# A change to a kernel

A Trainium2 kernel in raw Bass. Each change is traced through the code before it is run; then its result is given, and at the end why.

## The inputs

From the reference program:

~~~python
kernel_name = 'mk_seq_preln_d2_jaxref_r8_5fc204'
~~~

The reference program's inputs, by name, type and shape:

~~~text
L0_attn_x: float32 [16, 512, 128]
L0_attn_in_proj_w: bfloat16 [512, 128]
L0_attn_out_proj_w: bfloat16 [128, 256]
L0_attn_conv_w: bfloat16 [256, 1, 4]
L0_attn_conv_b: bfloat16 [256]
L0_attn_dt_proj_w: bfloat16 [256, 64]
L0_attn_dt_proj_b: bfloat16 [256]
L0_attn_x_proj_w: bfloat16 [96, 256]
L0_attn_A_log: bfloat16 [256, 16]
L0_attn_D_skip: bfloat16 [256]
L0_ffn_Wg: float32 [128, 8]
L0_ffn_bg: float32 [8]
L0_ffn_W1: float32 [8, 128, 128]
L0_ffn_b1: float32 [8, 128]
L0_ffn_W2: float32 [8, 128, 128]
L0_ffn_b2: float32 [8, 128]
L1_attn_gamma: float32 [128]
L1_attn_w_qkv: float32 [128, 3072]
L1_attn_w_out: float32 [1024, 128]
L1_ffn_Wr: float32 [48, 128]
L1_ffn_W1: float32 [48, 4, 128, 128]
L1_ffn_b1: float32 [48, 4, 128]
L1_ffn_W2: float32 [48, 4, 128, 32]
L1_ffn_b2: float32 [48, 4, 32]
~~~

## The kernel

This version passes the check below. Parts that the changes do not touch are left out, as marked.

~~~python
from contextlib import ExitStack
import numpy as np
import concourse.bass as bass
from concourse import mybir
F32 = mybir.dt.float32
F32R = mybir.dt.float32r
BF16 = mybir.dt.bfloat16
I32 = mybir.dt.int32
U32 = mybir.dt.uint32
I16 = mybir.dt.int16
U16 = mybir.dt.uint16
ALU = mybir.AluOpType
ACT = mybir.ActivationFunctionType
AX = mybir.AxisListType
P = 128
SEQ = 512
BATCH = 16
TPB = SEQ // P
NTILE = BATCH * TPB
TOKENS = BATCH * SEQ
EPS = 1e-5
TAPS = 4
NST = 16
# ... lines 24 to 32 left out
SEG = 4
# ... lines 34 to 36 left out
def constants(nc, ctx, prefix, specs, cst):
    tiles = {name: ctx.enter_context(nc.sbuf_tensor(prefix + name, shape, dt)) for name, shape, dt, _ in specs}
    loads = [(tiles[name][tuple([slice(None)] * len(shape))], cst[key]) for name, shape, dt, key in specs]
    return tiles, loads
ATTENTION_CONSTANTS = (
    ("w_q", [P, HEADS * DH], F32, "w_q"), ("w_k", [P, HEADS * DH], F32, "w_k"), ("w_v", [P, HEADS * DH], F32, "w_v"),
    ("w_o", [P, HEADS * DH // P, P], F32, "w_o"), ("gamma", [P, 1], F32, "gamma"), ("w_r", [P, NE1], F32, "w_r"),
    ("ident", [P, P], F32, "ident_f"))
CHOICE_CONSTANTS = (
    ("ident", [P, P], F32, "ident_f"),
# ... lines 47 to 55 left out
    ("b1", [P, NE1, SEG], F32, "e_b1"),
    ("b2", [P, NE1], F32, "e_b2"))
def mamba_and_experts(nc, c, cst, x_all, decay_home, hc_home, NB):
    x_dram = c["x"].rearrange("(t p) d -> p t d", p=P)
    with ExitStack() as ctx:
        def sb(name, shape, dt):
            return ctx.enter_context(nc.sbuf_tensor("a_" + name, shape, dt))
        def pb(name, shape, dt=F32):
            return ctx.enter_context(nc.psum_tensor("a_" + name, shape, dt))
        def sem(name):
            return ctx.enter_context(nc.semaphore("a_" + name))
        w_in = sb("w_in", [P, 4, P], BF16)
        w_out = sb("w_out", [P, 2, P], BF16)
        w_xp = sb("w_xp", [P, 2, P], BF16)
        w_dt = sb("w_dt", [P, 2, P], BF16)
        conv_w = sb("conv_w", [P, 2, TAPS], BF16)
        conv_b = sb("conv_b", [P, 2], BF16)
        dt_b = sb("dt_b", [P, 2], BF16)
        skip = sb("skip", [P, 2], BF16)
        a_log = sb("a_log", [P, 2, NST], BF16)
        pick_b = sb("pick_b", [P, NST, P], BF16)
        pick_e = sb("pick_e", [P, NE0, P], BF16)
        ident_b = sb("ident_b", [P, P], BF16)
        ident_f = sb("ident_f", [P, P], F32)
        w_gate = sb("w_gate", [P, NE0], F32)
        b_gate = sb("b_gate", [P, NE0], F32)
        w1 = sb("w1", [P, NE0, P], F32)
        b1 = sb("b1", [P, NE0], F32)
        w2 = sb("w2", [P, NE0, P], F32)
        b2 = sb("b2", [P, P], F32)
        rank8 = sb("rank8", [P, NE0], F32)
        scal = sb("scal", [P, 2 * TAPS + 6], F32)
        a_neg = sb("a_neg", [P, 2, NST], F32)
        a_exp = sb("a_exp", [P, 2, NST], F32)
# ... lines 90 to 95 stand in the diff
        mix_stats = sb("mix_stats", [P, TPB, 6], F32)
        mix_moments = sb("mix_moments", [P, TPB, 2], F32)
        mix_rstd = sb("mix_rstd", [P, TPB], F32)
        var_eps = sb("var_eps", [P, TPB], F32)
        centred = sb("centred", [P, TPB, P], F32)
        xn = sb("xn", [P, TPB, P], BF16)
        xn_t = sb("xn_t", [P, SEQ], BF16)
        x_pad = sb("x_pad", [P, 2, TAPS - 1 + SEQ], BF16)
# ... lines 104 to 112 left out
        dt_raw = sb("dt_raw", [P, 2, SEQ], BF16)
        dt_v = sb("dt_v", [P, 2, SEQ], BF16)
        ex = sb("ex", [P, 2, SEQ], F32)
        ln1 = sb("ln1", [P, 2, SEQ], F32)
        ser = sb("ser", [P, 2, SEQ], F32)
        lp = sb("lp", [P, 2, SEQ], BF16)
        delta = sb("delta", [P, 2, 2, SEQ], BF16)
        du = sb("du", [P, 2, 2, SEQ], F32)
# ... lines 121 to 141 left out
        turn_bf = wide[:, 0, :].bitcast(BF16)
        up_bank = (wide[:, 0, :], s_ps[:, :])
        mixture = wide[:, 1, :]
        gate_in, gate_logit, gate_top, gate_rank, gate_one = (
# ... lines 146 to 151 stand in the diff
        sp_go = sem("sp_go")
        v_const = sem("v_const")
        norm_stats = sem("norm_stats")
        norm_sums = sem("norm_sums")
        norm_root = sem("norm_root")
        normed = sem("normed")
# ... lines 158 to 166 left out
        c_stored = sem("c_stored")
        c_loaded = tuple(sem("c_loaded%d" % k) for k in range(4))
        dted = sem("dted")
# ... lines 170 to 175 stand in the diff
        du_done = sem("du_done")
        b_made = sem("b_made")
        drove = sem("drove")
# ... lines 179 to 198 left out
        chose_t = sem("chose_t")
        choice_out = sem("choice_out")
        upped = sem("upped")
# ... lines 202 to 217 stand in the diff
                engine.wait_ge(semaphore, count)
        def wide_row(t):
            return t.unsqueeze(2).to_broadcast([P, TPB, P])
        def tiles(n):
            return x_all[:, bass.ds(n * TPB, TPB), :]
# ... lines 223 to 230 stand in the diff
                sp.wait_ge(proj_out, s + 1)
                sp.sem_inc(sp_go, 1)
                wait(sp, c_loaded[3], 16 * s)
                sp.sem_inc(sp_go, 1)
                sp.dma_start(bc_rows, proj[RANK + NST:RANK + 2 * NST, par, :]).then_inc(c_stored, 16)
                sp.wait_ge(c_stored, 16 * (s + 1))
                sp.sem_inc(sp_go, 1)
                for k in range(4):
                    wait(sp, hc_made, (s - 1) * NST + (k + 1) * CH)
                    sp.sem_inc(sp_go, 1)
                    sp.dma_start(c_row[:, k * CH:(k + 1) * CH, :],
                                 bc_rows[k * CH:(k + 1) * CH, :].partition_broadcast(P)).then_inc(c_loaded[k], 16)
            c_rows(0, 0)
            for dst, src in c["later"][0]:
                sp.dma_start(dst, src).then_inc(c["later"][1], 16)
            c_rows(1, 1)
            with sp.Fori(2, NB, 2) as s:
# ... lines 248 to 250 left out
        def _(pool):
            pool.memset(m_half[:, :], -0.5).then_inc(prepared, 1)
            pool.memset(eps_t[:, :], EPS).then_inc(prepared, 1)
# ... lines 254 to 260 stand in the diff
                pool.wait_ge(norm_root, 3 * s + 1)
                pool.tensor_tensor(rstd[:, :], var_eps[:, :], m_half[:, :], ALU.pow).then_inc(norm_root, 1)
                pool.tensor_tensor(centred[:, :, :], tiles(s), wide_row(moments[:, :, 0]),
                                   ALU.subtract).then_inc(norm_root, 1)
                pool.wait_ge(norm_root, 3 * s + 3)
# ... lines 266 to 276 stand in the diff
                pool.wait_ge(delta_done, s + 1)
                pool.wait_ge(u_done, s + 1)
                wait(pool, drove, (s - 1) * NST)
                pool.tensor_tensor(du[:, par, :, :], delta[:, par, :, :], u[:, :, :], ALU.mult).then_inc(du_done, 1)
            def gate(s):
                pool.wait_ge(sig_done, 2 * s + 2)
                wait(pool, yg_done, s)
                pool.tensor_tensor(gz[:, :, :], z[:, :, :], sig_z[:, :, :], ALU.mult).then_inc(gz_done, 1)
            def hcs(s, n):
# ... lines 286 to 289 left out
                pool.tensor_tensor(hc[:, n % 2, :, :], h[:, n % 4, :, :],
                                   c_row[:, n, :].unsqueeze(1).to_broadcast([P, 2, SEQ]),
                                   ALU.mult).then_inc(hc_made, 1)
            def gated(m):
# ... lines 294 to 296 left out
                pool.tensor_tensor(yg[:, :, :], yt[:, :, :], gz[:, :, :], ALU.mult).then_inc(yg_done, 1)
            def residual(m):
                pool.wait_ge(mix_out, m + 1)
                pool.tensor_tensor(tiles(m), tiles(m), mix[:, :, :], ALU.add).then_inc(x1_done, 1)
            def mix_normalise(m):
                pool.wait_ge(mix_sums, m + 1)
                pool.tensor_tensor(var_eps[:, :], mix_moments[:, :, 1], eps_t[:, :], ALU.add).then_inc(mix_root, 1)
                pool.wait_ge(mix_root, 3 * m + 1)
                pool.tensor_tensor(mix_rstd[:, :], var_eps[:, :], m_half[:, :], ALU.pow).then_inc(mix_root, 1)
                pool.tensor_tensor(centred[:, :, :], tiles(m), wide_row(mix_moments[:, :, 0]),
                                   ALU.subtract).then_inc(mix_root, 1)
                pool.wait_ge(mix_root, 3 * m + 3)
                wait(pool, xf_flipped, m)
                pool.tensor_tensor(xf[:, :, :], centred[:, :, :], wide_row(mix_rstd[:, :]),
                                   ALU.mult).then_inc(mix_normed, 1)
            def sequence(i, par, prep, post):
                for n in range(NST):
# ... lines 314 to 317 left out
                    if n == 1 and prep:
                        normalise(i + 1)
# ... lines 320 to 324 left out
                    if n == 4 and post:
                        mix_normalise(i - 1)
                    if prep:
# ... lines 328 to 337 stand in the diff
                sequence(i, 0, True, True)
                sequence(i + 1, 1, True, True)
            sequence(NB - 2, 0, True, True)
            sequence(NB - 1, 1, False, True)
            hcs(NB - 1, NST - 1)
            gated(NB - 1)
            residual(NB - 1)
# ... lines 345 to 353 stand in the diff
                act.activation(xn_t[:, :], turn_bf[:, 0:SEQ], ACT.Copy).then_inc(flip_out, 1)
            def x_copy(s):
                act.wait_ge(in_made, 3 * s + 1)
                act.activation(x_pad[:, :, TAPS - 1:], wide[:, :, :], ACT.Copy).then_inc(in_out, 1)
# ... lines 358 to 360 left out
            def conv_bias(s):
                act.wait_ge(in_out, 3 * s + 2)
                wait(act, u_done, s)
                for k in range(2):
                    ins = act.activation(xc[:, k, :], conv[:, k, :], ACT.Identity, bias=scal[:, 8 + k:9 + k])
# ... lines 366 to 370 left out
            def sigmoid_x(s):
                act.wait_ge(xc_done, s + 1)
                wait(act, u_done, s)
                act.activation(sig_x[:, :, :], xc[:, :, :], ACT.Sigmoid).then_inc(sig_done, 1)
            def sigmoid_z(s):
                act.wait_ge(in_out, 3 * s + 3)
                act.activation(sig_z[:, :, :], z[:, :, :], ACT.Sigmoid).then_inc(sig_done, 1)
# ... lines 378 to 382 left out
            def dt_copy(s):
                act.wait_ge(dted, s + 1)
                wait(act, delta_done, s)
                act.activation(dt_raw[:, :, :], wide[:, :, :], ACT.Copy).then_inc(dt_out, 1)
            def dt_bias(s):
                act.wait_ge(dt_out, s + 1)
                for k in range(2):
                    ins = act.activation(dt_v[:, k, :], dt_raw[:, k, :], ACT.Identity, bias=scal[:, 10 + k:11 + k])
                ins.then_inc(dt_v_done, 1)
            def soft_exp(s):
# ... lines 393 to 407 stand in the diff
                if n == 0:
                    act.wait_ge(delta_done, s + 1)
                wait(act, scanned, s * NST + n - 3)
                act.activation(decay[:, n % 4, 0, :], delta[:, par, 0, :], ACT.Exp, scale=a_neg[:, 0, n:n + 1])
                act.activation(decay[:, n % 4, 1, 1:], delta[:, par, 1, 1:], ACT.Exp,
                               scale=a_neg[:, 1, n:n + 1]).then_inc(decayed, 1)
# ... lines 414 to 417 left out
            def skip_part(s):
                act.wait_ge(u_done, s + 1)
                wait(act, yt_done, s)
                for k in range(2):
                    ins = act.activation(ud[:, k, :], u[:, k, :], ACT.Copy, scale=scal[:, 12 + k:13 + k])
# ... lines 423 to 436 left out
            def gelus(m, *experts):
                for e in experts:
                    act.wait_ge(upped, m * NE0 + e + 1)
                    wait(act, downed, m * NE0 + e - 1)
                    act.activation(act_h[:, e % 2, :], up_bank[e % 2], ACT.Gelu, bias=b1[:, e:e + 1]).then_inc(gelued, 1)
            def sequence(i, par, prep, post, tail):
                for n in range(NST):
# ... lines 444 to 468 left out
                    if prep:
                        norm_flip(i + 1) if n == 2 else None
                        conv_bias(i + 1) if n == 4 else None
                        dt_bias(i + 1) if n == 8 else None
# ... lines 473 to 481 stand in the diff
            conv_bias(0)
            z_copy(0)
# ... lines 484 to 494 stand in the diff
            sequence(1, 1, True, True, False)
            with nc.Fori(2, NB - 2, 2, engines=(mybir.EngineType.Activation,), hint_back_edge=True) as i:
                sequence(i, 0, True, True, True)
# ... lines 498 to 502 left out
            mix_copy(NB - 1)
            xf_copy(NB - 1)
            choice_copies(NB - 1)
# ... lines 506 to 522 stand in the diff
                for t in range(TPB):
                    ins = dve.bn_stats(stats[:, t, :], tiles(s)[:, t, :])
                ins.then_inc(norm_stats, 1)
                dve.wait_ge(norm_stats, s + 1)
                dve.sem_inc(v_go, 1)
                for t in range(TPB):
                    ins = dve.bn_aggr(moments[:, t, :], stats[:, t, :])
                ins.then_inc(norm_sums, 1)
            def silu(s):
                dve.wait_ge(sig_done, 2 * s + 1)
                wait(dve, ud_done, s)
                wait(dve, du_done, s)
# ... lines 535 to 541 stand in the diff
                dve.wait_ge(y_out, m + 1)
                dve.wait_ge(ud_done, m + 1)
                wait(dve, yg_done, m)
                dve.tensor_tensor(yt[:, :, :], yb[:, :, :], ud[:, :, :], ALU.add).then_inc(yt_done, 1)
# ... lines 546 to 557 left out
            def choose(m):
# ... lines 559 to 563 left out
                dve.tensor_tensor(gate_logit, gate_in, per_expert(b_gate[:, :]), ALU.add).then_inc(choosing, 1)
# ... lines 565 to 569 left out
                dve.tensor_tensor(gate_rank, gate_top, per_expert(rank8[:, :]), ALU.mult).then_inc(choosing, 1)
# ... lines 571 to 576 left out
                dve.tensor_scalar(choice[:, :, MASK_ROW:MASK_ROW + NE0], gate_one, -1.0, SHUT,
                                  ALU.add, ALU.mult).then_inc(chosen, 1)
            def add_mixture(m):
                dve.wait_ge(downed, (m + 1) * NE0)
                dve.tensor_tensor(tiles(m), tiles(m), mixture.rearrange("p (t d) -> p t d", d=P),
                                  ALU.add).then_inc(x2_done, 1)
            def drives(s, n, par):
                if n == 0:
                    dve.wait_ge(du_done, s + 1)
                wait(dve, scanned, s * NST + n)
                dve.wait_ge(b_made, s * NST + n + 1)
                dve.tensor_tensor(drive[:, :, :], du[:, par, :, :], b_ps[:, :].unsqueeze(1).to_broadcast([P, 2, SEQ]),
                                  ALU.mult).then_inc(drove, 1)
            def scan(s, n):
# ... lines 591 to 593 left out
                dve.tensor_tensor_scan(h[:, n % 4, :, :].rearrange("p a b -> p (a b)"),
                                       decay[:, n % 4, :, :].rearrange("p a b -> p (a b)"),
                                       drive[:, :, :].rearrange("p a b -> p (a b)"),
                                       0.0, ALU.mult, ALU.add).then_inc(scanned, 1)
            def sequence(i, par, prep, post, tail):
                for n in range(NST):
# ... lines 600 to 605 left out
                    log_part(i + 1) if n == 12 and prep else None
                    scan(i, n)
                    if n == 0 and prep:
                        if isinstance(i, int) and i == 0:
# ... lines 610 to 618 stand in the diff
                sequence(i, 0, True, True, True)
                sequence(i + 1, 1, True, True, True)
            sequence(NB - 2, 0, True, True, True)
            sequence(NB - 1, 1, False, True, True)
            add_mixture(NB - 2)
            with_skip(NB - 1)
            mix_stat(NB - 1)
            choose(NB - 1)
# ... lines 627 to 635 stand in the diff
                for t in range(TPB):
                    ins = pe.transpose(turn_bf[:, t * P:(t + 1) * P], xn[:, t, :], ident_b[:, :])
                ins.then_inc(flipped, 1)
            def x_half(s):
                pe.wait_ge(flip_out, s + 1)
                wait(pe, x2_done, s - 2)
                for k in range(2):
                    ins = pe.matmul(wide[:, k, :], w_in[:, k, :], xn_t[:, :], start=True, stop=True)
                ins.then_inc(in_made, 1)
            def convolve(s):
                pe.wait_ge(in_out, 3 * s + 1)
                for k in range(2):
                    for tap in range(TAPS):
                        ins = pe.matmul(wide[:, k, :], conv_d[:, k * TAPS + tap, :], x_pad[:, k, tap:tap + SEQ],
                                        start=tap == 0, stop=tap == TAPS - 1)
                ins.then_inc(in_made, 1)
            def z_half(s):
                pe.wait_ge(in_out, 3 * s + 2)
                for k in range(2):
                    ins = pe.matmul(wide[:, k, :], w_in[:, 2 + k, :], xn_t[:, :], start=True, stop=True)
                ins.then_inc(in_made, 1)
            def project(s):
                pe.wait_ge(u_done, s + 1)
                pe.wait_ge(in_out, 3 * s + 3)
                for k in range(2):
                    ins = pe.matmul(wide[:, 0, :], w_xp[:, k, :], u[:, k, :], start=k == 0, stop=k == 1)
                ins.then_inc(projed, 1)
            def dt_project(s, par):
                pe.wait_ge(proj_out, s + 1)
                for k in range(2):
                    ins = pe.matmul(wide[:, k, :], w_dt[:, k, :], proj[:, par, :], start=True, stop=True)
                ins.then_inc(dted, 1)
            def pick(s, n, par):
                pe.wait_ge(proj_out, s + 1) if n == 0 else None
                wait(pe, drove, s * NST + n)
                pe.matmul(b_ps[:, :], pick_b[:, n, :], proj[:, par, :], start=True, stop=True).then_inc(b_made, 1)
            def add_up(s, n):
# ... lines 673 to 675 left out
                for k in range(2):
                    ins = pe.matmul(y_ps[:, k, :], ident_f[:, :], hc[:, n % 2, k, :],
                                    start=n == 0, stop=n == NST - 1)
                ins.then_inc(y_added, 1)
            def mix_up(m):
                pe.wait_ge(yg_done, m + 1)
                for t in range(TPB):
                    for k in range(2):
                        ins = pe.matmul(s_ps[:, t * P:(t + 1) * P], yg[:, k, t * P:(t + 1) * P], w_out[:, k, :],
                                        start=k == 0, stop=k == 1)
                ins.then_inc(mixed, 1)
            def xf_turn(m):
                pe.wait_ge(mix_normed, m + 1)
                for t in range(TPB):
                    ins = pe.transpose(s_ps[:, t * P:(t + 1) * P], xf[:, t, :], ident_f[:, :])
                ins.then_inc(xf_flipped, 1)
            def gate_logits(m):
                pe.wait_ge(xf_out, m + 1)
                for t in range(TPB):
                    ins = pe.matmul(gate_in[:, t, :], xf_s[:, t * P:(t + 1) * P], w_gate[:, :], start=True, stop=True)
                ins.then_inc(logits_made, 1)
            def choice_turn(m):
                pe.wait_ge(chosen, m + 1)
                for t in range(TPB):
                    ins = pe.transpose(s_ps[:, t * P:(t + 1) * P], choice[:, t, :], ident_f[:, :])
                ins.then_inc(chose_t, 1)
            def biases(m, last=False):
# ... lines 703 to 705 left out
                for t in range(TPB):
                    pe.matmul(mixture[:, t * P:(t + 1) * P], choice_s[:, t * P:(t + 1) * P], b2[:, :],
                              start=t == 0, stop=False, skip_group_check=True)
            def up(m, e):
# ... lines 710 to 713 left out
                pe.matmul(up_bank[e % 2], w1[:, e, :], xf_s[:, :], start=True, stop=False)
                pe.matmul(up_bank[e % 2], pick_e[:, e, :], mask_s[:, :], start=False, stop=True).then_inc(upped, 1)
            def down(m, e):
                pe.wait_ge(gelued, m * NE0 + e + 1)
                for t in range(TPB):
                    ins = pe.matmul(mixture[:, t * P:(t + 1) * P], act_h[:, e % 2, t * P:(t + 1) * P], w2[:, e, :],
# ... lines 720 to 725 left out
            def sequence(i, par, prep, post, tail):
                for n in range(NST):
# ... lines 728 to 747 left out
                        z_half(i + 1) if n == 4 else None
                        dt_project(i + 1, 1 - par) if n == 7 else None
                    gate_logits(i - 1) if n == 5 and post else None
# ... lines 751 to 761 stand in the diff
            with nc.Fori(2, NB - 2, 2, engines=(mybir.EngineType.PE,), hint_back_edge=True) as i:
                sequence(i, 0, True, True, True)
                sequence(i + 1, 1, True, True, True)
# ... lines 765 to 775 left out
def attention(nc, c, w, loaded, x_all, keys, logits_all, run_max, NB):
    with ExitStack() as ctx:
        def sb(name, shape, dt=F32):
            return ctx.enter_context(nc.sbuf_tensor("b_" + name, shape, dt))
        def pb(name, shape, dt=F32):
            return ctx.enter_context(nc.psum_tensor("b_" + name, shape, dt))
        def sem(name):
            return ctx.enter_context(nc.semaphore("b_" + name))
        w_q, w_k, w_v, w_o, gamma, w_r, ident = (w[spec[0]] for spec in ATTENTION_CONSTANTS)
        gain = sb("gain", [P, 1])
        eps_t = sb("eps_t", [P, TPB])
        m_half = sb("m_half", [P, TPB])
        p_half = sb("p_half", [P, TPB])
        stats = sb("stats", [P, TPB, 6])
        moments = sb("moments", [P, TPB, 2])
        var_eps = sb("var_eps", [P, TPB])
        rstd = sb("rstd", [P, TPB])
# ... lines 793 to 795 left out
        xn = sb("xn", [P, TPB, P])
# ... lines 797 to 814 left out
        prepared = sem("prepared")
# ... lines 816 to 819 left out
        norm_sums = sem("norm_sums")
        norm_root = sem("norm_root")
# ... lines 822 to 826 left out
        normed = sem("normed")
# ... lines 828 to 870 left out
        def _(sp):
            for dst, src in c["last"][0]:
                sp.dma_start(dst, src).then_inc(c["last"][1], 16)
            for i in range(NB):
                sp.wait_ge(x3_done, i + 1)
                sp.dma_start(out_t[:, bass.ds(i * TPB, TPB), :],
                             x_all[:, bass.ds(i * TPB, TPB), :]).then_inc(x3_stored, 16)
                sp.wait_ge(row_normed, i + 1)
                sp.dma_start(rows_t[:, bass.ds(i * TPB, TPB), 0:P], xl[:, :, :]).then_inc(row_stored, 16)
            sp.wait_ge(x3_stored, 16 * NB)
            sp.wait_ge(row_stored, 16 * NB)
        @block.gpsimd
        def _(pool):
            pool.memset(m_half[:, :], -0.5).then_inc(prepared, 1)
            pool.memset(eps_t[:, :], EPS).then_inc(prepared, 1)
            pool.memset(p_half[:, :], 0.5).then_inc(prepared, 1)
            pool.memset(run_max[:, :], -3.0e38).then_inc(prepared, 1)
            pool.wait_ge(prepared, 4)
            def root(sums_made, root_made, n, count):
                pool.wait_ge(sums_made, n + 1)
                pool.tensor_tensor(var_eps[:, :], moments[:, :, 1], eps_t[:, :], ALU.add).then_inc(g_step, 1)
                pool.wait_ge(g_step, count)
                pool.tensor_tensor(rstd[:, :], var_eps[:, :], m_half[:, :], ALU.pow).then_inc(root_made, 1)
            def length(n):
                pool.wait_ge(sq_made, n + 1)
                pool.tensor_tensor(norm_len[:, :], sq_norm[:, :], p_half[:, :], ALU.pow).then_inc(len_made, 1)
            def even(i, g):
                pool.wait_ge(inverted, i * NU + g + 1)
                pool.sem_inc(go, 1)
                for h in range(2):
                    pool.tensor_scalar(probs[:, g % 4, h, :], probs[:, g % 4, h, :], inv[:, g % 4, h:h + 1], None,
                                       ALU.mult).then_inc(evened, 1)
            def sequence(i, first, more):
                for g in range(NU):
# ... lines 905 to 908 left out
                    if more and AT_NORM.get(g) == 1:
                        root(norm_sums, norm_root, i + 1, i * 2 + 2)
                    if more and AT_NORM.get(g) == 2:
                        length(i + 1)
            root(norm_sums, norm_root, 0, 1)
# ... lines 914 to 922 left out
        def _(act):
            act.wait_ge(loaded, 16 * len(ATTENTION_CONSTANTS))
# ... lines 925 to 929 left out
            def exps(i, g, h):
                act.wait_ge(maxed, i * NU + g + 1) if h == 0 else None
                ins = act.activation(probs[:, g % 4, h, :], s_ps[:, g % 2, h, :], ACT.Exp,
# ... lines 933 to 976 left out
        def _(dve):
            dve.wait_ge(loaded, 16 * len(ATTENTION_CONSTANTS))
            dve.wait_ge(prepared, 4)
            dve.tensor_scalar(gain[:, :], gamma[:, :], 1.0, None, ALU.add).then_inc(v_prepared, 1)
            def tiles(n):
                return x_all[:, bass.ds(n * TPB, TPB), :]
# ... lines 983 to 987 left out
            def bn_aggr(n, made, sums_made):
                dve.wait_ge(made, n + 1)
                dve.sem_inc(go, 1)
                for t in range(TPB):
                    ins = dve.bn_aggr(moments[:, t, :], stats[:, t, :])
                ins.then_inc(sums_made, 1)
            def norm_step(n, k):
                if k == 0:
                    bn_stats(n, stats_made)
                if k == 1:
                    bn_aggr(n, stats_made, norm_sums)
                if k == 2:
                    dve.wait_ge(norm_root, n + 1)
                    dve.tensor_tensor(sq_norm[:, :], moments[:, :, 1], rstd[:, :], ALU.mult).then_inc(sq_step, 1)
                    dve.wait_ge(sq_step, 2 * n + 1)
                    dve.tensor_tensor(sq_norm[:, :], sq_norm[:, :], rstd[:, :], ALU.mult).then_inc(sq_step, 1)
                    dve.wait_ge(sq_step, 2 * n + 2)
                    dve.tensor_scalar(sq_norm[:, :], sq_norm[:, :], float(P), 0.0, ALU.mult,
                                      ALU.max).then_inc(sq_made, 1)
                if k == 3:
# ... lines 1008 to 1012 left out
                    dve.scalar_tensor_tensor(xscale[:, :], xscale[:, :], float(P) ** 0.5, rstd[:, :],
                                             ALU.mult, ALU.mult).then_inc(scale_made, 1)
                if k == 4:
                    dve.wait_ge(scale_made, n + 1)
                    for t in range(TPB):
                        ins = dve.tensor_scalar(xn[:, t, :], tiles(n)[:, t, :], moments[:, t, 0:1],
                                                xscale[:, t:t + 1], ALU.subtract, ALU.mult)
                    ins.then_inc(normed, 1)
            def q_copy(n, j, first=False):
                dve.wait_ge(q_made, n * NPAIR + j + 1)
                dve.wait_ge(scored, n * NU + 4 * j - 4) if not first or j >= 2 else None
                dve.tensor_scalar(q_t[:, j % 2, :], m_ps[:, :], DH ** -0.5, None, ALU.mult).then_inc(q_out, 1)
# ... lines 1025 to 1042 left out
            def residual(i):
                dve.wait_ge(projected, i + 1)
                dve.tensor_tensor(tiles(i), tiles(i), m_ps[:, :].rearrange("p (t d) -> p t d", d=P),
                                  ALU.add).then_inc(x3_done, 1)
# ... lines 1047 to 1050 left out
            def row_norm(i):
                dve.wait_ge(row_root, i + 1)
                dve.wait_ge(row_stored, i * 16) if not isinstance(i, int) or i else None
                for t in range(TPB):
                    ins = dve.tensor_scalar(xl[:, t, 0:P], tiles(i)[:, t, :], moments[:, t, 0:1],
                                            rstd[:, t:t + 1], ALU.subtract, ALU.mult)
                ins.then_inc(row_normed, 1)
            def logit_copy(i):
# ... lines 1059 to 1061 left out
                dve.tensor_scalar(plain(i), lg, 0.0, None, ALU.add).then_inc(row_copied, 1)
# ... lines 1063 to 1143 left out
        def _(pe):
            pe.wait_ge(loaded, 16 * len(ATTENTION_CONSTANTS))
            def norm_turn(n, first=False):
                pe.wait_ge(normed, n + 1)
                if not first:
                    pe.wait_ge(v_out, n * NPAIR)
                for t in range(TPB):
                    ins = pe.transpose(m_ps[:, t * P:(t + 1) * P], xn[:, t, :], ident[:, :])
# ... lines 1152 to 1289 left out
def chosen_experts(nc, c, cst, w, loaded, keys, logits, run_max):
# ... lines 1291 to 1298 left out
    RW = 4
    SEG_OUT = P // SEG
    with ExitStack() as ctx:
        def sb(name, shape, dt=F32):
            return ctx.enter_context(nc.sbuf_tensor("c_" + name, shape, dt))
        def pb(name, shape, dt=F32):
            return ctx.enter_context(nc.psum_tensor("c_" + name, shape, dt))
        def sem(name):
            return ctx.enter_context(nc.semaphore("c_" + name))
        ident, ones, ones_b, before, fresh, code, part, tile_no, e_mask, place, b1, b2 = (
# ... lines 1309 to 1337 left out
        w1 = sb("w1", [P, RW, SEG, P])
        w2 = sb("w2", [P, RW, SEG, SEG_OUT])
# ... lines 1340 to 1371 left out
        w_in = [sem(f"w_in{k}") for k in range(RW)]
# ... lines 1373 to 1394 left out
        def _(sp):
            def weights(e):
                k = e % RW
                wait(sp, downed, e - RW + 1)
                sp.dma_start(w1[:, k, :, :], cst["e_w1"][e, :, :, :]).then_inc(w_in[k], 16)
                sp.dma_start(w2[:, k, :, :], cst["e_w2"][e, :, :, :]).then_inc(w_in[k], 16)
            sp.wait_ge(raised, 1)
            sp.dma_start(rows.rearrange("(t p) d -> p t d", p=P)[:, :, P:ROW], logits).then_inc(rows_done, 16)
# ... lines 1403 to 1405 left out
        def _(pool):
# ... lines 1407 to 1415 left out
            def add(e):
                pool.wait_ge(weighed, e + 1)
                wait(pool, added, 32 * e)
                for h in range(2):
                    pool.indirect_dma_start(
                        out=out, out_offset=bass.IndirectOffsetOnAxis(ap=slot_token[:, e, h:h + 1], axis=0),
                        in_=yw[:, e % 4, h, :], in_offset=None, compute_op=ALU.add).then_inc(added, 16)
            pool.wait_ge(top_out, 1)
            pool.tensor_tensor(logits, logits, top_row[:, :].unsqueeze(1).to_broadcast([P, NTILE, NE1]),
                               ALU.subtract).then_inc(lowered, 1)
# ... lines 1426 to 1428 left out
            for e in range(NE1):
                add(e)
# ... lines 1431 to 1434 left out
        def _(act):
# ... lines 1436 to 1443 left out
            def gelu(e, s):
                act.wait_ge(upped, SEG * e + s + 1)
                wait(act, downed, e - 1)
                act.activation(hid[:, e % 2, s, :], h_ps[:, s % 2, 0:2 * P], ACT.Gelu,
                               bias=b1[:, e, s:s + 1]).then_inc(gelued, 1)
            def y_out(e):
                act.wait_ge(downed, e + 1)
                wait(act, turned, e - 1)
                act.activation(y[:, e % 2, :], y_ps[:, 0:2 * P], ACT.Identity, bias=b2[:, e:e + 1]).then_inc(y_read, 1)
            act.wait_ge(loaded, 16 * len(CHOICE_CONSTANTS))
            act.wait_ge(lowered, 1)
            act.activation(logits, logits, ACT.Exp).then_inc(raised, 1)
# ... lines 1456 to 1474 left out
        def _(pe):
# ... lines 1476 to 1517 left out
            def up(e, s):
                n = SEG * e + s
                if s == 0:
                    pe.wait_ge(w_in[e % RW], 32 * (e // RW + 1))
                    pe.wait_ge(flip_out, e + 1)
                wait(pe, gelued, n - 1)
                pe.matmul(h_ps[:, s % 2, 0:2 * P], w1[:, e % RW, s, :], xg_t[:, e % 2, :], start=True,
                          stop=True).then_inc(upped, 1)
            def down(e):
                pe.wait_ge(gelued, SEG * e + SEG)
                wait(pe, y_read, e)
                for s in range(SEG):
                    ins = pe.matmul(y_ps[s * SEG_OUT:(s + 1) * SEG_OUT, 0:2 * P], w2[:, e % RW, s, :],
# ... lines 1531 to 1541 left out
            pe.wait_ge(loaded, 16 * len(CHOICE_CONSTANTS))
# ... lines 1543 to 1574 left out
        def _(dve):
# ... lines 1576 to 1586 left out
            def narrow(g, n):
                at, value = cut_u if n < 16 else cut_l, 2.0 ** (15 - n % 16)
                dve.wait_ge(counted[g], n + 1)
                own(dve.tensor_reduce(count[:, g, :], n_ps[:, g, 0:TILES_AT_ONCE * GE].rearrange(
                    "p (t e) -> p e t", e=GE), AX.X, ALU.add))
                own(dve.tensor_scalar(bit[:, g, :], count[:, g, :], float(CAP), value, ALU.is_ge, ALU.mult))
                own(dve.scalar_tensor_tensor(at[:, g, :], bit[:, g, :], -value / 2 if n % 16 < 15 else -1.0,
                                             at[:, g, :], ALU.add, ALU.add))
            def halve(g):
                at = across(cut_u[:, g, :], GE)
                own(dve.tensor_tensor(marks[:, g, :, :], upper[:, g, :, :], at, ALU.is_equal))
                own(dve.tensor_tensor(second[:, g, :, :], lower[:, g, :, :], marks[:, g, :, :], ALU.mult))
                own(dve.tensor_tensor(marks[:, g, :, :], upper[:, g, :, :], at, ALU.is_gt))
                own(dve.tensor_scalar(above[:, g, :, :], marks[:, g, :, :], 65535.0, None, ALU.mult))
                own(dve.tensor_tensor(second[:, g, :, :], second[:, g, :, :], above[:, g, :, :], ALU.add))
            def test(q):
# ... lines 1603 to 1609 left out
                own(dve.tensor_tensor(tests[:, 2, :, :], tests[:, 2, :, :], tests[:, 0, :, :], ALU.mult))
            def chain(q):
                by_expert = [tests[:, k, :, :].rearrange("p t e -> p e t") for k in range(4)]
                wait(dve, ranked, q)
                dve.tensor_tensor(kept[:, 1, :, :], by_expert[3], by_expert[0], ALU.mult)
                own(dve.tensor_tensor(kept[:, 0, :, :], by_expert[2], by_expert[1], ALU.add))
                for k in range(2):
                    ins = dve.tensor_tensor_scan(run[:, k, :, :].rearrange("p e t -> p (e t)"),
                                                 fresh[:, :, :].rearrange("p e t -> p (e t)"),
                                                 kept[:, k, :, :].rearrange("p e t -> p (e t)"), 0.0,
                                                 ALU.mult, ALU.add)
                ins.then_inc(chained, 1)
            def digits(q):
                dve.wait_ge(ranked, q + 1)
                own(dve.scalar_tensor_tensor(order[:, :, :, :].rearrange("p k e t -> p (k e t)"),
                                             r_ps[:, :, :, :].rearrange("p k e t -> p (k e t)"), 1.0,
                                             kept[:, :, :, :].rearrange("p k e t -> p (k e t)"), ALU.add, ALU.mult))
                own(dve.scalar_tensor_tensor(slot[:, :, :], order[:, 0, :, :].rearrange("p e t -> p t e"), -1.0,
                                             order[:, 1, :, :].rearrange("p e t -> p t e"), ALU.add, ALU.add))
# ... lines 1629 to 1649 left out
            def with_tile(hf):
                dve.tensor_tensor(coded[:, half(hf), 1, :], hot_b[:, half(hf), :, :].rearrange("p t a e -> p t (a e)"),
                                  tile_full[:, half(hf), :], ALU.mult).then_inc(tiled, 1)
            def collect(q):
                dve.wait_ge(inverted, 2 * q + 2)
                own(dve.tensor_copy(token[:, :, :], o_ps[:, 0:128].rearrange("p (b e) -> p b e", e=8)))
                own(dve.scalar_tensor_tensor(token[:, :, :], o_ps[:, 128:256].rearrange("p (b e) -> p b e", e=8),
                                             float(P), token[:, :, :], ALU.mult, ALU.add))
                wait(dve, placed, q)
                dve.tensor_tensor(spread[:, :, :, :], token[:, :, :].unsqueeze(2).to_broadcast([P, 16, 2, 8]),
                                  e_mask[:, :, :].unsqueeze(1).to_broadcast([P, 16, 2, 8]),
                                  ALU.mult).then_inc(grouped, 1)
# ... lines 1662 to 1665 left out
            def result(e):
# ... lines 1667 to 1670 left out
                for h in range(2):
                    ins = dve.tensor_scalar(yw[:, e % 4, h, :], back_ps[:, h * P:(h + 1) * P],
                                            xg[:, e % RX, h, P + e:P + e + 1], inv[:, e % 2:e % 2 + 1],
                                            ALU.mult, ALU.mult)
                ins.then_inc(weighed, 1)
            dve.wait_ge(loaded, 16 * len(CHOICE_CONSTANTS))
            dve.memset(cut_u[:, :, :], 0)
            own(dve.memset(cut_l[:, :, :], 32768))
            for n in range(32):
# ... lines 1680 to 1685 left out
                if n == 0:
                    dve.wait_ge(top_t, 1)
                    own(dve.tensor_reduce(top[:, :], m_ps[0:NE1, 0:P], AX.X, ALU.max))
                    own(dve.tensor_scalar(top_diag[:, :], ident[0:NE1, 0:NE1], top[:, 0:1], None, ALU.mult))
# ... lines 1690 to 1720 left out
def host_arrays(a):
# ... lines 1722 to 1724 left out
    pick_b = np.zeros((P, NST, P), bf)
    for n in range(NST):
        pick_b[RANK + n, n, :] = 1
    pick_e = np.zeros((P, NE0, P), bf)
    for e in range(NE0):
        pick_e[MASK_ROW + e, e, :] = 1
    w_xp = np.zeros((P, 2, P), bf)
    w_xp[:, :, :RANK + 2 * NST] = chan(a["L0_attn_x_proj_w"].T)
    w_dt = np.zeros((P, 2, P), bf)
    w_dt[:RANK] = a["L0_attn_dt_proj_w"].T.reshape(RANK, 2, P)
    b2 = np.zeros((P, P), np.float32)
    b2[:NE0] = a["L0_ffn_b2"]
    out = {
        "w_in": a["L0_attn_in_proj_w"].T.reshape(P, 4, P),
        "w_out": chan(a["L0_attn_out_proj_w"].T),
        "w_xp": w_xp, "w_dt": w_dt,
        "conv_w": chan(a["L0_attn_conv_w"].reshape(2 * P, TAPS)),
        "conv_b": chan(a["L0_attn_conv_b"]), "dt_b": chan(a["L0_attn_dt_proj_b"]),
        "skip": chan(a["L0_attn_D_skip"]), "a_log": chan(a["L0_attn_A_log"]),
        "pick_b": pick_b, "pick_e": pick_e,
        "ident_b": np.eye(P).astype(bf), "ident_f": np.eye(P, dtype=np.float32),
        "w_gate": a["L0_ffn_Wg"], "b_gate": a["L0_ffn_bg"],
        "w1": a["L0_ffn_W1"].transpose(1, 0, 2), "b1": a["L0_ffn_b1"].T,
        "w2": a["L0_ffn_W2"].transpose(1, 0, 2), "b2": b2,
        "rank8": np.tile(np.arange(NE0, 0, -1, dtype=np.float32), (P, 1)),
# ... lines 1750 to 1777 left out
def program(nc, x, out, cst):
    rows = nc.dram_tensor("token_rows", [TOKENS, ROW], F32).ap()
    with ExitStack() as ctx:
# ... lines 1781 to 1784 left out
        choice, choice_loads = constants(nc, ctx, "choice_", CHOICE_CONSTANTS, cst)
        x_all = ctx.enter_context(nc.sbuf_tensor("x_all", [P, NTILE, P], F32))
        with ExitStack() as stream_ctx:
            weights, weight_loads = constants(nc, stream_ctx, "attention_", ATTENTION_CONSTANTS, cst)
# ... lines 1789 to 1810 left out
~~~

## The check

Each version is built for the chip and then run in the instruction-level simulator with its race detector on. The run must end, and the outputs must be finite and agree with the reference within bounds. A version can fail by a data race, a semaphore race, a deadlock, NaN or inf, wrong values, a read of memory that it has not written, or a refusal by the build. The simulator fills memory that was never written with NaN and refuses most reads of bytes that still belong to an earlier tile.

## Change 1, to the kernel above

~~~diff
--- before.py
+++ after.py
@@ -90,6 +90,7 @@
         conv_d = sb("conv_d", [P, 2 * TAPS, P], BF16)
         eps_t = sb("eps_t", [P, TPB], F32)
         m_half = sb("m_half", [P, TPB], F32)
+        warm = sb("warm", [P, 1], F32)
         stats = sb("stats", [P, TPB, 6], F32)
         moments = sb("moments", [P, TPB, 2], F32)
         rstd = sb("rstd", [P, TPB], F32)
@@ -146,6 +147,10 @@
             s_ps[:, k * TPB * NE0:(k + 1) * TPB * NE0].rearrange("p (t e) -> p t e", e=NE0) for k in range(5))
         bc_rows = nc.dram_tensor("a_c_rows", [NST, SEQ], BF16).ap()
         loaded = sem("loaded")
+        x_first = sem("x_first")
+        small_loaded = sem("small_loaded")
+        early_loaded = sem("early_loaded")
+        a_exped = sem("a_exped")
         x_loaded = sem("x_loaded")
         prepared = sem("prepared")
         v_go = sem("v_go")
@@ -170,6 +175,7 @@
         dt_out = sem("dt_out")
         dt_v_done = sem("dt_v_done")
         soft_done = sem("soft_done")
+        relu_done = sem("relu_done")
         ser_done = sem("ser_done")
         lp_done = sem("lp_done")
         delta_done = sem("delta_done")
@@ -202,16 +208,15 @@
         gelued = sem("gelued")
         downed = sem("downed")
         x2_done = sem("x2_done")
-        NLOAD = 20
-        loads = [(w_in[:, :, :], cst["w_in"]), (w_out[:, :, :], cst["w_out"]), (w_xp[:, :, :], cst["w_xp"]),
-                 (w_dt[:, :, :], cst["w_dt"]), (conv_w[:, :, :], cst["conv_w"]), (conv_b[:, :], cst["conv_b"]),
-                 (dt_b[:, :], cst["dt_b"]), (skip[:, :], cst["skip"]), (a_log[:, :, :], cst["a_log"]),
-                 (pick_b[:, :, :], cst["pick_b"]), (pick_e[:, :, :], cst["pick_e"]),
-                 (ident_b[:, :], cst["ident_b"]), (ident_f[:, :], cst["ident_f"]), (w_gate[:, :], cst["w_gate"]),
-                 (b_gate[:, :], cst["b_gate"].partition_broadcast(P)), (w1[:, :, :], cst["w1"]),
-                 (b1[:, :], cst["b1"]), (w2[:, :, :], cst["w2"]), (b2[:, :], cst["b2"]),
-                 (rank8[:, :], cst["rank8"])]
-        assert len(loads) == NLOAD
+        small_loads = [(ident_b[:, :], cst["ident_b"]), (conv_w[:, :, :], cst["conv_w"]),
+                       (conv_b[:, :], cst["conv_b"]), (dt_b[:, :], cst["dt_b"]), (skip[:, :], cst["skip"]),
+                       (a_log[:, :, :], cst["a_log"])]
+        early_loads = [(w_in[:, :, :], cst["w_in"]), (w_xp[:, :, :], cst["w_xp"]), (w_dt[:, :, :], cst["w_dt"])]
+        late_loads = [(pick_b[:, :, :], cst["pick_b"]), (ident_f[:, :], cst["ident_f"]),
+                      (w_out[:, :, :], cst["w_out"]), (w_gate[:, :], cst["w_gate"]),
+                      (b_gate[:, :], cst["b_gate"].partition_broadcast(P)), (rank8[:, :], cst["rank8"]),
+                      (b2[:, :], cst["b2"]), (pick_e[:, :, :], cst["pick_e"]), (w1[:, :, :], cst["w1"]),
+                      (b1[:, :], cst["b1"]), (w2[:, :, :], cst["w2"])]
         CH = NST // 4
         def wait(engine, semaphore, count):
             if not isinstance(count, int) or count > 0:
@@ -223,8 +228,12 @@
         block = ctx.enter_context(nc.Block())
         @block.sync
         def _(sp):
-            sp.dma_start(x_all[:, 0:TPB, :], x_dram[:, 0:TPB, :]).then_inc(loaded, 16)
-            for dst, src in loads:
+            sp.dma_start(x_all[:, 0:TPB, :], x_dram[:, 0:TPB, :]).then_inc(x_first, 16)
+            for dst, src in small_loads:
+                sp.dma_start(dst, src).then_inc(small_loaded, 16)
+            for dst, src in early_loads:
+                sp.dma_start(dst, src).then_inc(early_loaded, 16)
+            for dst, src in late_loads:
                 sp.dma_start(dst, src).then_inc(loaded, 16)
             sp.dma_start(x_all[:, TPB:, :], x_dram[:, TPB:, :]).then_inc(x_loaded, 16)
             def c_rows(s, par):
@@ -254,7 +263,7 @@
             pool.memset(choice[:, :, :], 0.0).then_inc(prepared, 1)
             pool.memset(x_pad[:, :, 0:TAPS - 1], 0.0).then_inc(prepared, 1)
             pool.memset(decay[:, :, 1, 0:1], 0.0).then_inc(prepared, 1)
-            pool.wait_ge(prepared, 6)
+            pool.wait_ge(prepared, 5)
             def normalise(s):
                 pool.wait_ge(norm_sums, s + 1)
                 pool.tensor_tensor(var_eps[:, :], moments[:, :, 1], eps_t[:, :], ALU.add).then_inc(norm_root, 1)
@@ -266,11 +275,11 @@
                 wait(pool, flipped, s)
                 pool.tensor_tensor(xn[:, :, :], centred[:, :, :], wide_row(rstd[:, :]), ALU.mult).then_inc(normed, 1)
             def half_series(s):
-                pool.wait_ge(soft_done, 5 * s + 4)
+                pool.wait_ge(soft_done, 4 * s + 3)
                 pool.tensor_tensor(ser[:, :, :], ser[:, :, :], ex[:, :, :], ALU.mult).then_inc(ser_done, 1)
             def deltas(s, par):
                 pool.wait_ge(lp_done, s + 1)
-                pool.wait_ge(soft_done, 5 * s + 2)
+                pool.wait_ge(relu_done, s + 1)
                 wait(pool, decayed, (s - 1) * NST)
                 pool.tensor_tensor(delta[:, par, :, :], dt_raw[:, :, :], lp[:, :, :], ALU.add).then_inc(delta_done, 1)
             def dus(s, par):
@@ -328,10 +337,10 @@
                         half_series(i + 1) if n == 10 else None
                         deltas(i + 1, 1 - par) if n == 12 else None
                         dus(i + 1, 1 - par) if n == 13 else None
-            normalise(0)
-            half_series(0)
-            deltas(0, 0)
-            dus(0, 0)
+            pool.wait_ge(norm_sums, 1)
+            pool.tensor_tensor(var_eps[:, :], moments[:, :, 1], eps_t[:, :], ALU.add).then_inc(norm_root, 1)
+            pool.wait_ge(norm_root, 1)
+            pool.tensor_tensor(rstd[:, :], var_eps[:, :], m_half[:, :], ALU.pow).then_inc(norm_root, 2)
             sequence(0, 0, True, False)
             sequence(1, 1, True, True)
             with nc.Fori(2, NB - 2, 2, engines=(mybir.EngineType.Pool,), hint_back_edge=True) as i:
@@ -345,9 +354,9 @@
             mix_normalise(NB - 1)
         @block.scalar
         def _(act):
-            act.wait_ge(loaded, 16 * (NLOAD + 1))
-            act.activation(a_exp[:, :, :], a_log[:, :, :], ACT.Exp).then_inc(prepared, 1)
-            act.wait_ge(prepared, 6)
+            act.wait_ge(small_loaded, 16 * len(small_loads))
+            act.activation(a_exp[:, :, :], a_log[:, :, :], ACT.Exp).then_inc(a_exped, 1)
+            act.wait_ge(prepared, 5)
             act.wait_ge(v_const, 5 + 2 * TAPS)
             def norm_flip(s):
                 act.wait_ge(flipped, s + 1)
@@ -393,15 +402,16 @@
                 act.wait_ge(dt_v_done, s + 1)
                 wait(act, ser_done, s)
                 act.activation(ex[:, :, :], dt_v[:, :, :], ACT.Abs).then_inc(soft_done, 1)
-                act.activation(dt_raw[:, :, :], dt_v[:, :, :], ACT.Relu).then_inc(soft_done, 1)
-                act.wait_ge(soft_done, 5 * s + 1)
+                act.wait_ge(soft_done, 4 * s + 1)
                 act.activation(ex[:, :, :], ex[:, :, :], ACT.Exp, scale=-1.0).then_inc(soft_done, 1)
+            def soft_relu(s):
+                act.activation(dt_raw[:, :, :], dt_v[:, :, :], ACT.Relu).then_inc(relu_done, 1)
             def soft_half(s):
-                act.wait_ge(soft_done, 5 * s + 3)
+                act.wait_ge(soft_done, 4 * s + 2)
                 wait(act, lp_done, s)
                 act.activation(ser[:, :, :], ex[:, :, :], ACT.Copy, scale=-0.5, bias=1.0).then_inc(soft_done, 1)
             def soft_ln(s):
-                act.wait_ge(soft_done, 5 * s + 3)
+                act.wait_ge(soft_done, 4 * s + 2)
                 wait(act, lp_done, s)
                 act.activation(ln1[:, :, :], ex[:, :, :], ACT.Ln, bias=1.0).then_inc(soft_done, 1)
             def decays(s, n, par):
@@ -473,9 +483,11 @@
                         if n == 9:
                             soft_exp(i + 1)
                             soft_half(i + 1)
+                            soft_relu(i + 1)
                     if post:
                         mix_copy(i - 1) if n == 3 else None
                         choice_copies(i - 1) if n == 7 else None
+            act.activation(warm[:, :], eps_t[:, 0:1], ACT.Sigmoid)
             norm_flip(0)
             x_copy(0)
             conv_copy(0)
@@ -484,11 +496,13 @@
             sigmoid_x(0)
             sigmoid_z(0)
             proj_copy(0, 0)
+            act.activation(warm[:, :], eps_t[:, 0:1], ACT.Exp)
             dt_copy(0)
             dt_bias(0)
             soft_exp(0)
             soft_half(0)
             soft_ln(0)
+            soft_relu(0)
             for n in range(3):
                 decays(0, n, 0)
             sequence(0, 0, True, False, False)
@@ -506,17 +520,20 @@
             gelus(NB - 1, *range(NE0))
         @block.vector
         def _(dve):
-            dve.wait_ge(loaded, 16 * (NLOAD + 1))
-            dve.wait_ge(prepared, 6)
-            dve.tensor_scalar(a_neg[:, :, :], a_exp[:, :, :], -1.0, None, ALU.mult).then_inc(v_const, 1)
-            dve.tensor_copy(scal[:, 0:8], conv_w[:, :, :].rearrange("p a b -> p (a b)")).then_inc(v_const, 1)
-            dve.tensor_copy(scal[:, 8:10], conv_b[:, :]).then_inc(v_const, 1)
-            dve.tensor_copy(scal[:, 10:12], dt_b[:, :]).then_inc(v_const, 1)
-            dve.tensor_copy(scal[:, 12:14], skip[:, :]).then_inc(v_const, 1)
-            dve.wait_ge(v_const, 5)
-            for k in range(2 * TAPS):
-                dve.tensor_scalar(conv_d[:, k, :], ident_b[:, :], scal[:, k:k + 1], None, ALU.mult).then_inc(v_const, 1)
-            dve.wait_ge(v_const, 5 + 2 * TAPS)
+            def constants_made():
+                dve.wait_ge(small_loaded, 16 * len(small_loads))
+                dve.tensor_copy(scal[:, 0:8], conv_w[:, :, :].rearrange("p a b -> p (a b)")).then_inc(v_const, 1)
+                dve.tensor_copy(scal[:, 8:10], conv_b[:, :]).then_inc(v_const, 1)
+                dve.tensor_copy(scal[:, 10:12], dt_b[:, :]).then_inc(v_const, 1)
+                dve.tensor_copy(scal[:, 12:14], skip[:, :]).then_inc(v_const, 1)
+                dve.wait_ge(v_const, 4)
+                for k in range(2 * TAPS):
+                    dve.tensor_scalar(conv_d[:, k, :], ident_b[:, :], scal[:, k:k + 1], None,
+                                      ALU.mult).then_inc(v_const, 1)
+                dve.wait_ge(prepared, 5)
+                dve.wait_ge(a_exped, 1)
+                dve.tensor_scalar(a_neg[:, :, :], a_exp[:, :, :], -1.0, None, ALU.mult).then_inc(v_const, 1)
+                dve.wait_ge(v_const, 5 + 2 * TAPS)
             def sums(s):
                 wait(dve, normed, s)
                 dve.sem_inc(v_go, 1)
@@ -535,7 +552,7 @@
                 dve.tensor_tensor(u[:, :, :], xc[:, :, :], sig_x[:, :, :], ALU.mult).then_inc(u_done, 1)
             def log_part(s):
                 dve.wait_ge(ser_done, s + 1)
-                dve.wait_ge(soft_done, 5 * s + 5)
+                dve.wait_ge(soft_done, 4 * s + 4)
                 wait(dve, delta_done, s)
                 dve.tensor_tensor(lp[:, :, :], ln1[:, :, :], ser[:, :, :], ALU.max).then_inc(lp_done, 1)
             def with_skip(m):
@@ -610,9 +627,29 @@
                             dve.wait_ge(x_loaded, 16)
                         sums(i + 1)
                     with_skip(i - 1) if n == 1 and post else None
+            def first_norm():
+                dve.wait_ge(norm_root, 3)
+                for t in range(TPB):
+                    ins = dve.tensor_scalar(xn[:, t, :], x_all[:, t, :], moments[:, t, 0:1], rstd[:, t:t + 1],
+                                            ALU.subtract, ALU.mult)
+                ins.then_inc(normed, 1)
+            def first_series():
+                dve.wait_ge(soft_done, 3)
+                dve.tensor_tensor(ser[:, :, :], ser[:, :, :], ex[:, :, :], ALU.mult).then_inc(ser_done, 1)
+            def first_delta():
+                dve.wait_ge(lp_done, 1)
+                dve.wait_ge(relu_done, 1)
+                dve.tensor_tensor(delta[:, 0, :, :], dt_raw[:, :, :], lp[:, :, :], ALU.add).then_inc(delta_done, 1)
+                dve.wait_ge(delta_done, 1)
+                dve.tensor_tensor(du[:, 0, :, :], delta[:, 0, :, :], u[:, :, :], ALU.mult).then_inc(du_done, 1)
+            dve.wait_ge(x_first, 16)
             sums(0)
+            constants_made()
+            first_norm()
             silu(0)
+            first_series()
             log_part(0)
+            first_delta()
             sequence(0, 0, True, False, False)
             sequence(1, 1, True, True, False)
             with nc.Fori(2, NB - 2, 2, engines=(mybir.EngineType.DVE,), hint_back_edge=True) as i:
@@ -627,9 +664,7 @@
             add_mixture(NB - 1)
         @block.tensor
         def _(pe):
-            pe.wait_ge(loaded, 16 * (NLOAD + 1))
-            pe.wait_ge(prepared, 6)
-            pe.wait_ge(v_const, 5 + 2 * TAPS)
+            pe.wait_ge(small_loaded, 16 * len(small_loads))
             def norm_turn(s):
                 pe.wait_ge(normed, s + 1)
                 wait(pe, dt_out, s)
@@ -751,11 +786,14 @@
                     if post and n >= 8:
                         experts(i - 1, n - 8, not prep)
             norm_turn(0)
+            pe.wait_ge(early_loaded, 16 * len(early_loads))
             x_half(0)
+            pe.wait_ge(v_const, 5 + 2 * TAPS)
             convolve(0)
             z_half(0)
             project(0)
             dt_project(0, 0)
+            pe.wait_ge(loaded, 16 * len(late_loads))
             pick(0, 0, 0)
             sequence(0, 0, True, False, False)
             sequence(1, 1, True, True, False)
~~~

### Trace

1. Hunks in order.
   - New SBUF tile `warm` [P,1].
   - New semaphores `x_first`, `small_loaded`, `early_loaded`, `a_exped` and `relu_done`.
   - The 20 loads are split into three lists; SP issues them on three semaphores, with x tile 0 on `x_first`.
   - Pool waits `prepared` 5. `soft_done` goes from 5 to 4 per sequence, and Relu moves to `relu_done`.
   - Pool's prologue keeps only var_eps and pow (increment 2).
   - ACT gets new entry waits, `soft_relu`, and two `warm` activations.
   - DVE gets `constants_made`, `first_norm`, `first_series`, `first_delta`.
   - PE's entry wait is spread over its prologue.

2. Load counts. small: ident_b, conv_w, conv_b, dt_b, skip, a_log = 6, so 96. early: w_in, w_xp, w_dt = 3, so 48. late: pick_b, ident_f, w_out, w_gate, b_gate, rank8, b2, pick_e, w1, b1, w2 = 11, so 176. The sum is 20, the old NLOAD, with no name lost. Every wait asks for the full total of its semaphore, so the Trainium skill's DMA page warning about partial counts is respected.

3. Does each reader of a loaded tensor still wait?
   - PE `norm_turn(0)` reads ident_b after `small_loaded`.
   - `x_half`, `project` and `dt_project` read w_in, w_xp and w_dt after `early_loaded` 48.
   - `pick` and later PE work follow `loaded` 176.
   - ACT reads a_log after `small_loaded`. It reads b1 only in `gelus`, after `act.wait_ge(upped, ...)`, which PE raises after its 176 wait.
   - DVE reads b_gate and rank8 in `choose`. Its opening lines are left out, but gate_in comes from PE's `gate_logits`, and even DVE's first `drives(0,0)` waits `b_made` 1, which `pick` raises after 176. That closes both.
   - x tile 0: DVE waits `x_first` 16. Pool reaches tile 0 only through later semaphores, and tile 1 keeps the `x_loaded` wait before `sums(1)`.

4. `prepared`: memsets of m_half, eps_t, choice, x_pad and decay give 5; a_exp now raises `a_exped`. Waiting for 5 therefore means all five memsets. PE no longer waits it, yet `convolve(0)` reads x_pad's edge. PE waits `v_const` 13 first. DVE's thirteenth increment is a_neg, issued after `dve.wait_ge(prepared, 5)`. Covered.

5. `v_const`: four copies give 4 and the wait is 4; eight conv_d give 12; a_neg gives 13 = 5 + 2*4. conv_d reads scal after the wait for 4. a_neg reads a_exp after `a_exped` 1. ACT waits 13 before any use of scal or a_neg. ACT raises `a_exped` before waiting on DVE, so there is no circle there.

6. First norm. DVE: `x_first`, bn_stats, `norm_stats` 1, bn_aggr, `norm_sums` 1. Pool: var_eps gives `norm_root` 1, waits 1, then pow adds 2 for 3. DVE `first_norm` waits 3, so rstd is complete, and its own moments are too, since Pool had waited on `norm_sums`. xn is written and `normed` becomes 1.
   For s=1, `sums(1)` waits `normed` 1 before overwriting stats and moments. Pool's `normalise(1)` waits `norm_sums` 2 before overwriting var_eps, which pow(0) read. DVE had waited 3 before producing that 2, so the overwrite is ordered though Pool never waits 3 itself. rstd is likewise safe from `first_norm`. The counts 4 and 6 match 3+1 and 3+3. s=2 continues with 7 and 9.

7. Is the increment of 2 legal? The Trainium skill's overview says compute semaphores increment by 1 against 16 for DMA. It shows no refusal of a larger step on a compute instruction. Semantically no wait asks for value 2, so the jump is harmless. A small open risk at build.

8. `normed` now has two incrementers. PE's wait for 1 can be met only by DVE, since Pool's increment in `normalise(1)` waits `flipped` 1, which PE raises after that wait. No ambiguity.

9. `soft_done`: Abs 1, Exp 2, half 3, Ln 4. Waits: Exp on 4s+1, half and Ln on 4s+2, series on 4s+3, log on 4s+4. At s=1 they are 5, 6, 6, 7, 8. The old numbering put half before Ln, and the placement of `soft_ln` in the loop is left out; it is an unchanged line, and the prologue has the same order.

10. Relu. It overwrites dt_raw and reads dt_v. `soft_exp` already waited `dt_v_done` s+1, which covers both dt_bias's read of dt_raw and its write of dt_v. Relu comes after `soft_exp` in the prologue and at n == 9. Could `dt_bias(s+1)` overwrite dt_v before Relu(s) has read it? `dt_copy(s+1)` waits `delta_done` s+1, and that delta waited `relu_done` s+1. Ordered. The same `delta_done` wait protects dt_raw from being rewritten under the previous delta. In the loop, Relu is issued at n=9 and deltas wait at n=12 on Pool; nothing ACT waits for inside Relu's path depends on that delta.

11. `first_series` on DVE: wait 3 covers ex (Exp) and ser (half). ser is rewritten and `ser_done` becomes 1. `log_part(0)` waits `ser_done` 1, which handles DVE's same-engine read after write, and `soft_done` 4. ACT's `soft_exp(1)` waits `ser_done` 1; Pool's increment to 2 needs `soft_done` 7, made after that. Single meaning.

12. `first_delta`: waits `lp_done` 1 and `relu_done` 1, writes delta half 0, then waits `delta_done` 1 before du. du also reads u, written by `silu(0)` on DVE with no direct wait. The chain u_done → `project` → proj_copy → dt → `soft_done` 3, waited by DVE, shows u complete. `drives(0,0)` waits `du_done` 1; Pool's dus(1) depends on `lp_done` 2, from n=12 of DVE's sequence, so it cannot meet that wait. Pool's deltas(2), reusing half 0, waits `lp_done` 3, after DVE's du(0) read, and `decayed` 16.

13. Pool enters `sequence(0, ...)` earlier. Its gate waits `sig_done` 2 and its hc multiplication reads h and c_row behind unseen but unchanged waits. `normalise(1)` is guarded as in step 6. deltas(1) and dus(1) wait `lp_done` 2, `relu_done` 2, `delta_done` 2 and `u_done` 2.

14. `warm`: eps_t is read after `prepared` 5 and has an initialised column 0. Two ACT writes of warm overlap in memory. The first precedes `flip_out` 1 in ACT's strict FIFO; PE waits that, and ACT later waits PE's results before the second write. warm is never read. Its growth is 4 bytes of payload per partition.

15. Legality: `first_norm` takes fp32 [P,1] pointer scalars of one dtype, SBUF to SBUF; the series and delta products use SBUF operands at full partitions, so no quadrant mismatch. Five more semaphores leave this phase below the 256 on the core, of which some are reserved, by the printed names.

16. Prologue deadlock: SP issues all the loads before any wait. DVE → Pool → DVE → PE flip → ACT → PE convolve → ACT → DVE silu → PE project → ACT soft → DVE series, log, delta → ACT decays. PE's 176 wait depends only on SP. The chain is acyclic.

17. Weighing: no fault is found. The riskiest new access is `first_delta`'s read of u and dt_raw on DVE, closed by `dve.wait_ge(relu_done, 1)` and the earlier `soft_done` wait. The residual doubts are the increment of 2 and the hidden lines. The forecast is a pass.

Verdict before the run: it passes the check (chance of passing: 88 in 100).

### Result

The version passed the check. It also gave the right result on a Trainium2 chip.

## Why change 1 passed

A near version failed with a semaphore race:

~~~text
SemaphoreRace: Activation (I-863) increments semaphore 107:a_prepared from 5 to 6 and is not ordered after Pool (I-197)'s wait for it >= 5, which can be met by Pool (I-191) (incremented it to 1), Pool (I-192) (incremented it to 2), Pool (I-193) (incremented it to 3), Pool (I-194) (incremented it to 4), Pool (I-195) (incremented it to 5) and also by Pool (I-191) (incremented it to 1), Pool (I-192) (incremented it to 2), Pool (I-193) (incremented it to 3), Pool (I-194) (incremented it to 4) and this update: on hardware the wait may pass after either.
~~~

From that version to this one:

~~~diff
--- before.py
+++ after.py
@@ -151,4 +151,5 @@
         small_loaded = sem("small_loaded")
         early_loaded = sem("early_loaded")
+        a_exped = sem("a_exped")
         x_loaded = sem("x_loaded")
         prepared = sem("prepared")
@@ -355,6 +356,6 @@
         def _(act):
             act.wait_ge(small_loaded, 16 * len(small_loads))
-            act.activation(a_exp[:, :, :], a_log[:, :, :], ACT.Exp).then_inc(prepared, 1)
-            act.wait_ge(prepared, 6)
+            act.activation(a_exp[:, :, :], a_log[:, :, :], ACT.Exp).then_inc(a_exped, 1)
+            act.wait_ge(prepared, 5)
             act.wait_ge(v_const, 5 + 2 * TAPS)
             def norm_flip(s):
@@ -530,5 +531,6 @@
                     dve.tensor_scalar(conv_d[:, k, :], ident_b[:, :], scal[:, k:k + 1], None,
                                       ALU.mult).then_inc(v_const, 1)
-                dve.wait_ge(prepared, 6)
+                dve.wait_ge(prepared, 5)
+                dve.wait_ge(a_exped, 1)
                 dve.tensor_scalar(a_neg[:, :, :], a_exp[:, :, :], -1.0, None, ALU.mult).then_inc(v_const, 1)
                 dve.wait_ge(v_const, 5 + 2 * TAPS)
@@ -627,5 +629,5 @@
                     with_skip(i - 1) if n == 1 and post else None
             def first_norm():
-                dve.wait_ge(norm_root, 2)
+                dve.wait_ge(norm_root, 3)
                 for t in range(TPB):
                     ins = dve.tensor_scalar(xn[:, t, :], x_all[:, t, :], moments[:, t, 0:1], rstd[:, t:t + 1],
~~~

The easiest place to break was the semaphore `prepared`. The new code has Pool wait `pool.wait_ge(prepared, 5)`, which should mean its own five memsets. That holds because ACT's Exp now ends in `.then_inc(a_exped, 1)`, so only the memsets raise `prepared`, and they make exactly 5.

In the near version the same Exp raised `prepared` too, six increments in all. The message names it: Activation I-863 takes the semaphore from 5 to 6 unordered with Pool I-197's wait for 5, which Pool I-191 to I-195 can meet, or I-191 to I-194 and I-863. The wait then no longer shows that all five memsets are done: it can pass with Pool I-195's still outstanding. ACT waits only for `small_loaded` before that Exp, so nothing orders it after Pool's wait or after the memsets that the wait counts. The deciding rule is the message's: a wait must not be satisfiable by different sets of increments.

The readers were recounted with it. ACT waits 5. DVE waits 5 and then `dve.wait_ge(a_exped, 1)` before `a_neg` reads `a_exp`. PE reads the zeroed edge of `x_pad` only after `v_const` 13, whose last increment follows both DVE waits.

The `norm_root` edit from 2 to 3 does not bear on this message. With a step of 2 from value 1, either threshold is first met at 3.

The trace in hindsight. The forecast was right. Step 4 decided it: five memsets, a wait of 5, and the Exp moved to `a_exped`. Step 5 added the `a_exped` wait before `a_neg`. Step 4 stated the count but did not spell out the mixed-increment race that a shared semaphore would give; the near run shows it. The result settles step 7's doubt about the increment of 2: it built and ran, also on the chip. Steps 3, 9 and 13 rested partly on left-out lines (the opening of `choose`, the place of `soft_ln`, the waits in `hcs`), and each said so or named them unseen.

To carry over. When a wait is lowered so that it covers only one engine's increments, check that every other engine's increment has moved off that semaphore or is ordered after the wait or after the increments that it counts, and that each reader of the moved producer waits on the new one.
